# A change to a kernel

A Trainium2 kernel in raw Bass. Each change is traced through the code before it is run; then its result is given, and at the end why.

## The inputs

From the reference program:

~~~python
kernel_name = 'mk_decoder_postln_d1_seqx_r8_5c6ec9'
~~~

The reference program's inputs, by name, type and shape:

~~~text
x: float32 [16, 64, 256]
ctx_1024: float32 [16, 64, 128]
L0_attn_Wq: float32 [256, 256]
L0_attn_Wk: float32 [256, 256]
L0_attn_Wv: float32 [256, 256]
L0_attn_Wo: float32 [256, 256]
L0_attn_Wbeta: float32 [256, 16]
L0_attn_ln_w: float32 [16, 16]
L0_attn_ln_b: float32 [16, 16]
L0_attn_Wg1: float32 [256, 16]
L0_attn_Wg2: float32 [16, 256]
L0_attn_norm_w: float32 [256]
L0_xattn_Wq: float32 [256, 2048]
L0_xattn_Wk: float32 [128, 2048]
L0_xattn_Wv: float32 [128, 2048]
L0_xattn_Wo: float32 [2048, 256]
L0_xattn_gq: float32 [128]
L0_xattn_gk: float32 [128]
L0_ffn_w_gate_up: float32 [1408, 256]
L0_ffn_w_down: float32 [256, 704]
~~~

## The kernel

This version passes the check below. Parts that the changes do not touch are left out, as marked.

~~~python
from contextlib import ExitStack
import concourse.bass as bass
from concourse import mybir
F32 = mybir.dt.float32
BF16 = mybir.dt.bfloat16
ALU = mybir.AluOpType
ACT = mybir.ActivationFunctionType
AX = mybir.AxisListType
P = 128
B, T, D = 16, 64, 256
H, DH, C = 16, 16, 16
NCH = T // C
KT = D // P
XH, XD, CD = 16, 128, 128
FF = 704
NT = B * T // P
CW = KT * B * C
G = KT * B
# ... lines 19 to 21 left out
FP = FF // 2
ROUND = 12582912.0
TTT_EPS, RMS_EPS, LN_EPS, Q_EPS = 1e-6, 1e-5, 1e-5, 1e-8
BANK = 512
GW = 2 * C + 32
NKU = 2 * XH
LT = NT - 1
KEY_PLACES = [(1, 2), (2, 2, 1, 1, 2, 1), (2, 2, 1, 1, 2, 1), (2, 3, 4, 2)]
def decoder_block(nc, x, ctx_in, Wq, Wk, Wv, Wo, Wbeta, ln_w, ln_b, Wg1, Wg2, norm_w,
                  XWq, XWk, XWv, XWo, gq, gk, w1_in, w2_in, out):
    stack = ExitStack()
    with stack:
        slab_words = 53200
        stack.enter_context(nc.sbuf_tensor("slab", [P, slab_words], F32))
        base = nc.sbuf_base - slab_words * 4
        cursor = [0]
        at_of = {}
        def place(name, words, dtype=F32, parts=P, over=None):
            n = words if dtype == F32 else words * 2
            if over:
                at_of[name] = at_of[over]
                return nc.alloc_sbuf_tensor_at(name, [parts, n], dtype, offset=base + at_of[over] * 4)
            at_of[name] = cursor[0]
            t = nc.alloc_sbuf_tensor_at(name, [parts, n], dtype, offset=base + cursor[0] * 4)
            cursor[0] += (words + 7) // 8 * 8
            assert cursor[0] <= slab_words, (name, cursor[0])
            return t
        ident = place("ident", P)
        ident_b = place("ident_b", P // 2, BF16)
        ones = place("ones", P)
        mask_h = place("mask_h", 32)
        tri = place("tri", C)
        eps_t = place("eps_t", 8)
        mhalf = place("mhalf", 16)
        gqs = place("gqs", 8)
        gks = place("gks", 8)
        ctx2 = place("ctx2", B * CD)
        mvo = place("mvo", XH * D)
        w1t = place("w1t", KT * FF, BF16)
        w2t = place("w2t", NK2 * D // 2, BF16)
        s1 = place("s1", 2 * FF)
        s2 = place("s2", D)
        wo = place("wo", KT * D)
        ogt = place("ogt", KT * B * T)
# ... lines 66 to 71 stand in the diff
        w2n = place("w2n", KT * FF)
        xwv = place("xwv", XH * XD)
        xwo = place("xwo", XH * D)
        assert cursor[0] <= kt_at + 6 * XH * P
        cursor[0] = kt_at + 6 * XH * P
        xt = place("xt", KT * B * T)
        xwvt = place("xwvt", XH * CD)
        assert cursor[0] <= after_kt
        cursor[0] = at_of["ctx2"] + G * (C + 32)
        ksq3 = place("ksq3", BANK)
        assert cursor[0] <= at_of["mvo"]
        cursor[0] = after_kt
        ak = place("ak", G * (C + 32), over="ctx2")
        ttt_at = cursor[0]
        at_of["kq"] = cursor[0]
        cursor[0] += NCH * G * 2 * C
        xn = place("xn", NT * D, over="kq")
        xwk = place("xwk", XH * XD)
        ctxt = place("ctxt", B * T)
        krow = place("krow", BANK, over="ctxt")
        pR = place("pR", NCH * CW)
        onehot = place("onehot", 64)
        kinv = place("kinv", P)
        idt_at = at_of["kinv"] - at_of["kq"]
        kqi = place("kqi", 2 * idt_at, over="kq")
        kq, idt = kqi[:, 0:NCH * G * 2 * C], kqi[:, idt_at:idt_at + 32]
        qbR = place("qbR", NCH * CW)
        sgR = place("sgR", NCH * CW)
        negeta = place("negeta", NCH * G)
        wR, wb, w2R = (place(n, KT * 32) for n in ("wR", "wb", "w2R"))
        nwc = place("nwc", KT * 32)
        chain_at = cursor[0]
# ... lines 104 to 109 left out
        wg2 = place("wg2", D)
        bgt = place("bgt", B * T)
        ss = place("ss", NCH * G)
        sd = place("sd", NCH * G)
        diag = place("diag", NW1 * P)
        w2q = place("w2q", KT * FF // 2, BF16)
        prelim_end = cursor[0]
        cursor[0] = chain_at
        khR, sq, gwx, xh = (place(n, w) for n, w in (("khR", CW), ("sq", CW), ("gwx", 2 * CW), ("xh", CW)))
        gw, gx = gwx[:, 0:CW], gwx[:, CW:2 * CW]
        dd = place("dd", CW, over="khR")
        uR = place("uR", CW, over="sq")
        us_ = place("us_", CW, over="gwx")
        ub = place("ub", 2 * CW)
        st = place("st", 2 * CW)
        sup = place("sup", CW)
        m12 = place("m12", 2 * G)
        m1, m2 = m12[:, 0:G], m12[:, G:2 * G]
        vs, sdc, rs, rn = (place(n, G) for n in ("vs", "sdc", "rs", "rn"))
        qhR, osq, oR = (place(n, CW) for n in ("qhR", "osq", "oR"))
        ovs, osd, ors = (place(n, G) for n in ("ovs", "osd", "ors"))
        cursor[0] = max(cursor[0], prelim_end)
        cursor[0] += 80
        kb = place("kb", 2 * CW)
# ... lines 134 to 139 stand in the diff
        ksq = (ksq0, ksq1, ksq2, ksq3)
        cursor[0] = at_of["wR"]
        rr = place("rr", D)
        assert cursor[0] <= chain_at
        cursor[0] = chain_at
        qt = place("qt", XH * P)
        pr = place("pr", 2 * XH * T)
        assert cursor[0] <= at_of["sup"]
        late = {}
        for n, w in (("pt", XH * T), ("x2", 3 * D), ("st6", 8), ("mv", 8), ("rstd", 8), ("am", 8), ("inv", 8),
                     ("sx", 8 * 3), ("sh", 16), ("qf", D), ("yd", D), ("x3", 2 * D)):
            late[n] = place(n, w)
        xq = place("xq", D // 2, BF16)
        xqt = place("xqt", KT * P // 2, BF16)
        hqt = place("hqt", NK2 * P // 2, BF16)
        rkb = place("rkb", 2 * XH * T)
        assert at_of["rkb"] == at_of["kb"] and XH * T == 2 * CW
        pt, x2, st6, mv, rstd, am, inv, sx, sh, qf, yd, x3 = late.values()
        cursor[0] = at_of["kq"] + NT * D
        x1t = place("x1t", 2 * KT * P)
        qsq = place("qsq", 2 * BANK)
        qsum = place("qsum", 2 * P)
        rw = place("rw", D)
        assert cursor[0] <= at_of["xwk"]
        cxp = place("cxp", XH * P)
        gs = place("gs", FF)
        assert cursor[0] <= at_of["pR"]
        xwq = []
        for n, at in enumerate((at_of["pR"], at_of["qbR"], at_of["sgR"], at_of["pR"] + KT * BANK)):
            cursor[0] = at
            xwq.append(place("xwq%d" % n, KT * BANK))
        cursor[0] = at_of["qbR"] + KT * BANK
        us = place("us", FF)
        assert cursor[0] <= at_of["sgR"]
        cursor[0] = at_of["sgR"] + KT * BANK
        sg = place("sg", FF)
        hq = place("hq", FF // 2, BF16)
        qraw_ss, rq, mx, sm, rsm = (place(n, XH) for n in ("qss", "rq", "mx", "sm", "rsm"))
        assert cursor[0] <= at_of["wR"]
        ps = stack.enter_context(nc.psum_tensor("ps", [P, 8 * BANK], F32))
        def bank(n, w=BANK, at=0):
            return ps[:, n * BANK + at:n * BANK + at + w]
        kroot = nc.dram_tensor("kroot", [2, B // 2, XH, T], F32).ap()
        kscale = nc.dram_tensor("kscale", [B, XH * T], F32).ap()
        sems = {}
        def sem(name):
            if name not in sems:
                sems[name] = stack.enter_context(nc.semaphore(name))
            return sems[name]
        def groups(ap, w):
            return ap.rearrange("p (g w) -> p g w", w=w)
        def spread(ap, n, w):
            return ap.rearrange("p (g o) -> p g o", o=1).broadcast_to([P, n, w])
        def per_feature(ap):
            return ap.rearrange("p (a o w) -> p a o w", o=1, w=32).broadcast_to([P, KT, B // 2, 32])
        def chunk4(ap):
# ... lines 196 to 201 stand in the diff
        def kq_half(t, c, hh):
            return kq_g[:, t, (c * KT + hh) * B:(c * KT + hh + 1) * B]
        def chunk_half(t, c, hh):
            return groups(t[:, (c * KT + hh) * B * C:(c * KT + hh + 1) * B * C], C)
        def feature_half(t, hh):
            return t[:, :].rearrange("p (c a b s) -> p a c b s", c=NCH, a=KT, b=B)[:, hh]
        EARLY = (slice(0, 2), slice(2, NT))
        def of_tiles(t, w, part):
            n = CW // KT // NT // w
            return t[:, 0:KT * NT * n * w].rearrange("p (a g w) -> p a g w", a=KT, w=w)[:, :, part.start * n:part.stop * n]
        def sums_of(t, part):
            return t[:, 0:G].rearrange("p (a g) -> p a g", a=KT)[:, :, 2 * part.start:2 * part.stop]
        def unit_of(n):
            return divmod(n, XH)
        jobs = []
        def job(kind, *key, by):
            jobs.append((kind, key, by))
        for n in range(4):
            job("xt", n, by="act" if n % 2 == 0 else "dve")
        for half in range(2):
            for hh in range(KT):
                job("k", hh, half, by="dve")
        for kind, by in (("q", "act"), ("v", "act")):
# ... lines 225 to 253 left out
        def pipeline():
            for i in range(-2, LT):
                yield i, i >= 0, i >= 1, i >= 2, i >= 3, i >= -1, i + 2 < NT
# ... lines 257 to 296 left out
        def _(sp):
            def load(dst, src, name):
                sp.dma_start(dst, src).then_inc(sem("ld_" + name), 16)
# ... lines 300 to 310 left out
            for j in range(4):
                src = ln_w.rearrange("h e -> (h e)").rearrange("(o a j w) -> o j a w", o=1, j=4, w=32)[:, j]
                load(wR[32 * j:32 * j + 32, :].rearrange("p (a w) -> p a w", w=32), src.broadcast_to([32, KT, 32]), "vec")
# ... lines 314 to 347 left out
            def load_xwq(qn):
                load(xwq[qn][:, :].rearrange("p (k n) -> p k n", k=KT),
                     XWq[:, qn * BANK:(qn + 1) * BANK].rearrange("(k p) n -> p k n", p=P), "xwq%d" % qn)
# ... lines 351 to 368 left out
            for i in range(NT + 3):
                if i >= 3:
                    t = i - 3
                    sp.wait_ge(sem("x3_ready"), t + 1)
                    sp.dma_start(o[t * P:(t + 1) * P, :], x3[:, (t % 2) * D:(t % 2 + 1) * D]).then_inc(sem("stored%d" % (t % 2)), 16)
                if i + 2 < NT:
                    scale_rows(i + 2)
            sp.wait_ge(sem("stored0"), 16 * (NT // 2))
            sp.wait_ge(sem("stored1"), 16 * (NT // 2))
        @block.tensor
        def _(pe):
            mm = nc.tensor.matmul
            def wait(pair):
                pe.wait_ge(*pair)
            def open_job(kind, *key):
                n = index_of[(kind, key)]
                if n >= 8:
                    wait(emptied_by(bank_left(n)))
                return job_banks[n]
            def done(ins):
                ins.then_inc(sem("job_done"), 1)
            def tiles(h):
                for g in range(h * B, (h + 1) * B):
                    for j in range(4):
# ... lines 393 to 401 stand in the diff
                              kq[part, col:col + C], start=True, stop=True)
                last.then_inc(sem("a_done"), 1)
            def with_identity(part, col):
                gap = idt_at - col
# ... lines 406 to 412 stand in the diff
                    if c < NCH - 1:
                        out, moving = ps[part, g * GW:(g + 1) * GW], with_identity(part, col)
                    else:
                        out, moving = ps[part, g * GW:g * GW + 2 * C], kq[part, col:col + 2 * C]
                    last = mm(out, st[part, g * 32:(g + 1) * 32], moving, start=g % (BANK // GW) == 0, stop=False,
                              skip_group_check=True)
                last.then_inc(sem("kh_done"), 1)
            def own_terms(c, h):
                pe.wait_ge(sem("at_ready"), c + 1)
                pe.wait_ge(sem("kbr_ready"), c + 1)
                pe.wait_ge(sem("ub_ready"), 4 * (2 * c + h + 1))
                w = C + 32 if c < NCH - 1 else C
                for g, j, part in tiles(h):
                    last = mm(ps[part, g * GW + C:g * GW + C + w], ub[part, g * 32:(g + 1) * 32],
                              ak[part, g * (C + 32):g * (C + 32) + w],
                              start=c == 0 and g % (BANK // GW) == 0, stop=True, skip_group_check=True)
                last.then_inc(sem("mg_done"), 1)
            pe.wait_ge(sem("consts"), 2)
            for n in range(4):
                half, kt_ = n // 2, n % 2
                if kt_ == 0:
                    pe.wait_ge(sem("ld_x%d" % half), 64)
                bk = open_job("xt", n)
                for t in range(4):
# ... lines 437 to 439 left out
            def projected(kind, w, hh, half):
                bk = open_job(kind, hh, half)
                for k in range(KT):
                    last = mm(bank(bk), w[:, k * D + hh * P:k * D + (hh + 1) * P],
                              xt[:, k * B * T + half * BANK:k * B * T + (half + 1) * BANK], start=k == 0, stop=k == KT - 1)
# ... lines 445 to 457 left out
            for half in range(2):
                bk = open_job("beta", half)
                for k in range(KT):
                    last = mm(bank(bk), wbg[:, k * P:(k + 1) * P],
                              xt[:, k * B * T + half * BANK:k * B * T + (half + 1) * BANK], start=k == 0, stop=k == KT - 1)
# ... lines 463 to 472 left out
            for hh in range(KT):
                for half in range(2):
                    bk = open_job("gate", hh, half)
                    done(mm(bank(bk), wg2[:, hh * P:(hh + 1) * P], bgt[:, half * BANK:(half + 1) * BANK], start=True, stop=True))
# ... lines 477 to 486 left out
            for n in range(3):
                bk = open_job("s1", n)
                w = min(BANK, NW1 * P - n * BANK)
                last = mm(bank(bk, w), ones[:, :], diag[:, n * BANK:n * BANK + w], start=True, stop=True)
# ... lines 491 to 503 left out
            for n in range(8):
                bk = open_job("mvo", n)
                for t in range(2):
                    h = n * 2 + t
                    last = mm(bank(bk, D, t * D), xwvt[:, h * CD:(h + 1) * CD], xwo[:, h * D:(h + 1) * D], start=True, stop=True)
# ... lines 509 to 515 left out
            done(mm(bank(bk, D), ones[:, :], diag[:, 0:D], start=True, stop=True))
# ... lines 517 to 529 left out
            def warm(bk, n):
                for _ in range(n):
                    mm(bank(bk), ident_b[:, :], w1t[:, 0:BANK], start=True, stop=True)
            def key_sum(n):
                half, h = unit_of(n)
                rows = slice(32 * (h % 4), 32 * (h % 4) + 32)
# ... lines 536 to 539 left out
                mm(bank(5)[rows, :], onehot[:, at:at + 32], ksq[n % 4][:, :], start=n < 4, stop=n >= NKU - 4,
                   skip_group_check=True).then_inc(sem("k_summed"), 1)
            def key_unit(n):
                if n == 0:
                    pe.wait_ge(sem("ld_xwk"), 16)
                if n < NKU:
# ... lines 546 to 548 left out
                    mm(bank(6 + n % 2), xwk[:, h * XD:(h + 1) * XD], ctxt[:, half * BANK:(half + 1) * BANK], start=True, stop=True)\
# ... lines 550 to 579 left out
            def open_turn(kind, i, n=0):
# ... lines 581 to 585 left out
                elif bk < 2:
                    pe.wait_ge(sem("q_copied"), 4 * NT)
                    pe.wait_ge(sem("q_squared"), 4 * NT)
                elif bk < 6:
                    pe.wait_ge(sem("s_read"), NT)
# ... lines 591 to 593 left out
            def q_quarter(i, qn):
# ... lines 595 to 602 left out
                for t in range(4):
                    for k in range(KT):
                        last = mm(bank(n % 2, P, t * P), xwq[qn][:, k * BANK + t * P:k * BANK + (t + 1) * P],
# ... lines 606 to 612 left out
            def square_sums(i, half):
                bk = open_tp("qsum", i, half)
                for j in range(2):
                    n = 4 * i + 2 * half + j
                    pe.wait_ge(sem("q_squared"), n + 1)
                    for t in range(4):
                        last = mm(ps[32 * t:32 * t + 32, bk * BANK:bk * BANK + P], onehot[:, 31 - j:63 - j],
                                  qsq[:, j * BANK + t * P:j * BANK + (t + 1) * P], start=j == 0, stop=j == 1)
                last.then_inc(sem("tp_done"), 1)
            def sums_by_token(i):
# ... lines 623 to 625 left out
                for half in range(2):
                    last = mm(bank(bk, XH // 2, half * XH // 2), qsum[:, half * P:(half + 1) * P], pick, start=True, stop=True)
                last.then_inc(sem("tp_done"), 1)
            def p_transpose(i):
                pe.wait_ge(sem("p_ready"), i + 1)
                for n in range(2):
                    bk = open_tp("pt", i, n)
                    for t in range(4):
                        col = (i % 2) * XH * T + (n * 4 + t) * P
                        last = nc.tensor.transpose(bank(bk, P, t * P), pr[:, col:col + P], ident[:, :])
                    last.then_inc(sem("tp_done"), 1)
            def scores(i, heads):
# ... lines 638 to 640 left out
                for h in heads:
                    for b2 in range(2):
                        last = mm(ps[b2 * T:(b2 + 1) * T, 4 * BANK + h * T:4 * BANK + (h + 1) * T],
# ... lines 644 to 647 left out
            def context_sum(i, n):
# ... lines 649 to 654 left out
                rows = slice(odd * T, odd * T + T)
                b = 2 * i + b2
                turn_done(mm(bank(bk), ctx2[rows, b * CD:(b + 1) * CD],
                             pt[rows, :].rearrange("p (h q) -> p h q", q=P)[:, :, b2 * T:(b2 + 1) * T], start=True, stop=True))
            def attention_out(i, heads):
                for h in heads:
# ... lines 661 to 663 left out
                    last = mm(bank(turn_banks[turn_of[("y", i, 0)]], D), context_of(i)[:, h * P:(h + 1) * P],
# ... lines 665 to 674 left out
            def gate_up(i, pieces):
                pe.wait_ge(sem("tp_evac"), tp_of[("xqt", i, 0)] + 1)
                for n in pieces:
                    bk = open_turn("gu", i, n)
                    col = (n % 2) * FF + (n // 2) * FP
                    for k in range(KT):
                        last = mm(bank(bk, FP), xqt[:, k * P:(k + 1) * P], w1t[:, k * 2 * FF + col:k * 2 * FF + col + FP],
# ... lines 682 to 691 left out
            def ffn_down(i):
                pe.wait_ge(sem("tp_evac"), tp_of[("hqt", i, 0)] + 1)
                bk = open_turn("down", i)
                for k in range(NK2):
                    w = P if k < NK2 - 1 else FFL
                    last = mm(bank(bk, D), hqt[0:w, k * P:(k + 1) * P], w2t[0:w, k * D:(k + 1) * D], start=k == 0, stop=k == NK2 - 1)
                turn_done(last)
            def ttt_out(i):
# ... lines 700 to 703 left out
                for k in range(KT):
                    last = mm(bank(bk, D), ogt[:, k * B * T + i * P:k * B * T + (i + 1) * P], wo[:, k * D:(k + 1) * D],
# ... lines 706 to 817 left out
        def _(act):
# ... lines 819 to 834 left out
            for n in range(0, 4, 2):
                bk = job_at("xt", n)
                emptied(A(xt_view(n), bank(bk).rearrange("p (b c s) -> p b c s", b=B, c=2), ACT.Copy))
            for hh in range(KT):
                for half in range(2):
                    bk = job_at("q", hh, half)
                    o = kq[:, :].rearrange("p (c a b t s) -> p c a t b s", c=NCH, a=KT, b=B, t=2)
                    for c in range(2):
                        ins = A(o[:, half * 2 + c, hh, 1], bank(bk, CW // 2, c * (CW // 2)).rearrange("p (b s) -> p b s", s=C), ACT.Silu)
                    emptied(ins)
            act.wait_ge(sem("k_sumsq"), 1)
            act.wait_ge(sem("consts"), 2)
            A(sd[:, :], ss[:, :], ACT.Sqrt, bias=eps_t[:, 0:1], scale=1.0).then_inc(sem("k_root"), 1)
            def chunk_halves(t, hh, half):
                return t[:, half * 2 * CW:(half + 1) * 2 * CW].rearrange("p (c a w) -> p c a w", c=2, a=KT)[:, :, hh]
            act.wait_ge(sem("wb_ready"), 2)
            for hh in range(KT):
                for half in range(2):
                    bk = job_at("v", hh, half)
                    emptied(A(chunk_halves(qbR, hh, half), bank(bk).rearrange("p (c w) -> p c w", c=2), ACT.Identity,
                              bias=wb[:, 3 * KT + hh:3 * KT + hh + 1], scale=wb[:, 2 * KT + hh:2 * KT + hh + 1]))
            for half in range(2):
                bk = job_at("beta", half)
                A(bgt[:, half * BANK:(half + 1) * BANK], bank(bk), ACT.Copy).then_inc(sem("bg_copied"), 1)
            for half in range(2):
                bk = job_at("beta", half)
                emptied(A(tmp1[:, half * BANK:(half + 1) * BANK], bank(bk), ACT.Sigmoid))
# ... lines 862 to 870 stand in the diff
                      ACT.Copy, scale=mask_of(h)).then_inc(sem("kb_ready"), 1)
            act.wait_ge(sem("ld_gain"), 32)
            act.wait_ge(sem("ld_nw"), 16 * KT)
            act.wait_ge(sem("ld_wo"), 16)
            for k in range(KT):
                A(wo[:, k * D:(k + 1) * D], wo[:, k * D:(k + 1) * D], ACT.Copy, scale=nwc[:, k:k + 1]).then_inc(sem("wo_scaled"), 1)
# ... lines 877 to 883 stand in the diff
            for hh in range(KT):
                for half in range(2):
                    bk = job_at("gate", hh, half)
                    emptied(A(chunk_halves(tmp1, hh, half), bank(bk).rearrange("p (c w) -> p c w", c=2), ACT.Sigmoid))
            for n in range(4):
                bk = job_at("xwvt", n)
                emptied(A(xwvt[:, n * BANK:(n + 1) * BANK], bank(bk), ACT.Copy))
            for n in range(3):
                bk = job_at("s1", n)
                w = min(BANK, NW1 * P - n * BANK)
                emptied(A(s1[:, n * BANK:n * BANK + w], bank(bk, w), ACT.Copy))
            for n in range(4):
                bk = job_at("w1t", n)
                k, part = n // 2, n % 2
                lo, hi = (0, 6) if part == 0 else (6, NW1)
                emptied(A(w1t[:, (k * NW1 + lo) * P:(k * NW1 + hi) * P], bank(bk).bitcast(BF16)[:, 0:(hi - lo) * P], ACT.Copy))
            k_blocks(1)
            for n in range(8):
                bk = job_at("mvo", n)
                emptied(A(mvo[:, n * BANK:(n + 1) * BANK], bank(bk), ACT.Copy))
            bk = job_at("s2", 0)
            emptied(A(s2[:, :], bank(bk, D), ACT.Copy))
            bk = job_at("w2t", 0)
            emptied(A(w2t[:, 0:3 * D], bank(bk).bitcast(BF16)[:, 0:3 * D], ACT.Copy))
            bk = job_at("w2t", 1)
            A(w2t[:, 3 * D:5 * D], bank(bk).bitcast(BF16)[:, 0:2 * D], ACT.Copy)
            emptied(A(w2t[0:FFL, 5 * D:6 * D], bank(bk)[0:FFL, :].bitcast(BF16)[:, 2 * D:3 * D], ACT.Copy))
            act.wait_ge(sem("q_terms"), KT * NCH)
            for hh in range(KT):
                o = feature_half(tmp1, hh)
                A(o, o, ACT.Copy, scale=wb[:, hh:hh + 1]).then_inc(sem("g_scaled"), 1)
            def key_unit(n):
                if n < NKU:
# ... lines 917 to 922 left out
                    A(o, bank(6 + n % 2).rearrange("p (i t) -> p i t", t=P), ACT.Copy, scale=gks[:, 1:2]).then_inc(sem("key_emptied"), 1)
                if n in (XH + 1, NKU):
# ... lines 925 to 928 left out
                    A(krow[:, :], bank(5), ACT.Sqrt, bias=eps_t[:, 1:2], scale=1.0 / XD).then_inc(sem("k_rooted"), 1)
            def root_of(src, dst, ready, n, done):
                act.wait_ge(sem(ready), n)
                A(dst, src, ACT.Sqrt, bias=eps_t[:, 0:1], scale=1.0 / DH).then_inc(sem(done), 1)
            def state_root(c, h):
                own = slice(h * B, (h + 1) * B)
# ... lines 935 to 944 left out
                A(of_tiles((osq, st)[n], 32, part), of_tiles(oR, 32, part), ACT.Square).then_inc(sem("o_squared"), 1)
            def gated_part_root(n):
                part = EARLY[n]
                act.wait_ge(sem("ovs_ready"), 2 * NCH - 2 + n)
                A(sums_of(osd, part), sums_of(ovs, part), ACT.Sqrt, bias=eps_t[:, 0:1], scale=1.0 / DH).then_inc(sem("osd_ready"), 1)
            def output_root(n):
                root_of(ovs[:, :], osd[:, :], "ovs_ready", n, "osd_ready")
            def last_root(n):
                part = EARLY[n // 2]
                act.wait_ge(sem("last_sums"), n + 1)
                A(sums_of(sdc, part), sums_of(vs, part), ACT.Sqrt, bias=eps_t[:, 0:1], scale=1.0 / DH).then_inc(sem("last_sd"), 1)
            units = iter(range(NKU + 1))
            def keys(n):
                for _ in range(n):
                    key_unit(next(units))
            keys(KEY_PLACES[0][0])
            A(eps_t[:, 2:3], eps_t[:, 1:2], ACT.Sqrt)
            keys(KEY_PLACES[0][1])
            for c in range(1, NCH):
                places = KEY_PLACES[c]
                state_root(c, 0)
                if c >= 2:
                    output_root(2 * c - 2)
# ... lines 968 to 977 stand in the diff
                if c < NCH - 1:
                    gated_square(c - 1)
                    keys(places[-1])
            gated_part_square(0)
            last_root(0)
            gated_part_root(0)
            keys(1)
            last_root(1)
            keys(places[-1] - 1)
            last_root(2)
            gated_part_square(1)
            def turn(kind, i, n=0):
                at = turn_of[(kind, i, n)]
                act.wait_ge(sem("turn_done"), at + 1)
                return turn_banks[at]
            def freed(ins):
                ins.then_inc(sem("turn_act"), 1)
            def q_copy(i, qn):
                n = 4 * i + qn
                act.wait_ge(sem("q_done"), n + 1)
                if qn == 0 and i >= 1:
                    act.wait_ge(sem("sc_done"), i)
                A(qt[:, qn * BANK:(qn + 1) * BANK], bank(n % 2), ACT.Copy).then_inc(sem("q_copied"), 1)
            def q_square(i, qn):
# ... lines 1002 to 1005 left out
                A(qsq[:, (n % 2) * BANK:(n % 2 + 1) * BANK], bank(n % 2), ACT.Square).then_inc(sem("q_squared"), 1)
# ... lines 1007 to 1009 left out
            def tp_out(kind, i, n=0):
                at = tp_of[(kind, i, n)]
                src = bank(2 + at % 2)
                act.wait_ge(sem("tp_done"), at + 1)
                if kind == "qsum":
                    ins = A(qsum[:, n * P:(n + 1) * P], src[:, 0:P], ACT.Copy)
                elif kind == "qss":
                    if i >= 1:
                        act.wait_ge(sem("rq_ready"), i)
                    if 1 <= i < LT:
                        ins = A(qraw_ss[:, :], src[:, 0:XH], ACT.Copy)
                    else:
                        ins = A(qraw_ss[:, :], src[:, 0:XH], ACT.Sqrt, bias=eps_t[:, 1:2], scale=1.0 / XD)
                elif kind == "pt":
                    ins = A(pt[:, n * BANK:(n + 1) * BANK], src, ACT.Copy)
                elif kind == "xqt":
                    ins = A(xqt[:, :], src.bitcast(BF16)[:, 0:KT * P], ACT.Copy)
                elif kind == "hqt":
                    o = src.bitcast(BF16)
                    A(hqt[:, 0:(NK2 - 1) * P], o[:, 0:(NK2 - 1) * P], ACT.Copy)
                    ins = A(hqt[0:FFL, (NK2 - 1) * P:NK2 * P], o[0:FFL, (NK2 - 1) * P:NK2 * P], ACT.Copy)
                else:
                    if i >= 2:
                        act.wait_ge(sem("q_done"), 4 * (i - 2) + 4)
                    ins = A(x1t[:, (i % 2) * D:(i % 2 + 1) * D], src[:, 0:D], ACT.Copy)
                ins.then_inc(sem("tp_evac"), 1)
            def context_out(i, n):
                b2, odd = n // 2, n % 2
                bk = turn("cp", i, n)
                if n == 0 and i == LT:
                    act.wait_ge(sem("sc_done"), NT)
# ... lines 1041 to 1043 left out
                freed(A(o, bank(bk).rearrange("p (h q) -> p h q", q=T), ACT.Copy))
# ... lines 1045 to 1047 left out
            def exp_p(i):
                act.wait_ge(sem("z_ready"), i + 1)
                z = pr[:, (i % 2) * XH * T:(i % 2 + 1) * XH * T]
                A(z, z, ACT.Exp, scale=XD ** -0.5).then_inc(sem("e_ready"), 1)
            def silu(i, n):
                act.wait_ge(*turn_emptied("gu", i, 2 * n))
                A(sg[:, n * FP:(n + 1) * FP], gs[:, n * FP:(n + 1) * FP], ACT.Silu, scale=sx[:, 8 * (i % 3):8 * (i % 3) + 1])\
# ... lines 1055 to 1136 left out
            norm_root(3 * NT - 2)
# ... lines 1138 to 1143 left out
            norm_root(3 * NT)
        @block.vector
        def _(dve):
# ... lines 1147 to 1152 left out
            def emptied(ins):
                ins.then_inc(sem("prep_dve"), 1)
            def job_at(kind, *key):
                n = index_of[(kind, key)]
                dve.wait_ge(sem("job_done"), n + 1)
                return job_banks[n]
            ffn_weights = {"w1": (w1n, NW1, D, w1q, slice(0, NW1)), "w2": (w2n, KT, FF, w2q, slice(NW1, NW1 + KT))}
            def weights_scale(name):
                src, n, w, q, at = ffn_weights[name]
                dve.wait_ge(sem("ld_" + name), 16)
                step(V.tensor_reduce(winv[:, at], groups(src[:, 0:n * w], w), AX.X, ALU.max, apply_absolute_value=True))
                step(V.tensor_scalar(wsc[:, at], winv[:, at], 1.0 / 127.0, Q_EPS, ALU.mult, ALU.max))
                V.reciprocal(winv[:, at], wsc[:, at]).then_inc(sem(name + "_scale"), 1)
            def weights_rounded(name):
                src, n, w, q, at = ffn_weights[name]
                dve.wait_ge(sem(name + "_scaled"), 1)
                V.tensor_scalar(q[:, 0:n * w], src[:, 0:n * w], ROUND, ROUND, ALU.add, ALU.subtract).then_inc(sem(name + "q_ready"), 1)
            for n in range(1, 4, 2):
                bk = job_at("xt", n)
                half, k = n // 2, n % 2
                o = xt[:, k * B * T:(k + 1) * B * T].rearrange("p (c b s) -> p b c s", c=NCH, b=B)[:, :, half * 2:half * 2 + 2]
                emptied(V.tensor_copy(o, bank(bk).rearrange("p (b c s) -> p b c s", b=B, c=2)))
            def row_major(t, hh, half):
# ... lines 1176 to 1181 stand in the diff
            for half in range(2):
                for hh in range(KT):
                    bk = job_at("k", hh, half)
                    emptied(V.transpose(row_major(kR, hh, half), bank(bk).rearrange("p (c w) -> p c w", c=2)))
            nk = sum(1 for j in jobs[:index_of[("k", (1, 1))] + 1] if j[2] == "dve")
            dve.wait_ge(sem("prep_dve"), nk)
            step(V.tensor_tensor(tmp1[:, :], kR[:, :], kR[:, :], ALU.mult))
            V.tensor_reduce(ss[:, :], groups(tmp1[:, :], DH), AX.X, ALU.add).then_inc(sem("k_sumsq"), 1)
            dve.wait_ge(sem("ld_wb"), 16)
            dve.wait_ge(sem("ld_wg"), 16)
            for k in range(KT):
                o = wbg[:, k * P:(k + 1) * P].rearrange("p (m r a) -> p m r a", r=DH // KT, a=KT)
                V.tensor_copy(o, wbeta[:, k * H:(k + 1) * H].rearrange("p (a m o) -> p m o a", a=KT, o=1)
                              .broadcast_to([P, H // KT, DH // KT, KT])).then_inc(sem("wbg_ready"), 1)
                dve.wait_ge(sem("wbg_ready"), 2 * k + 1)
                V.tensor_copy(o[:, :, 1], wg1[:, k * DH:(k + 1) * DH].rearrange("p (m a) -> p m a", a=KT)).then_inc(sem("wbg_ready"), 1)
            dve.wait_ge(sem("k_sumsq"), 1)
            weights_scale("w1")
            weights_scale("w2")
            dve.wait_ge(sem("k_root"), 1)
            step(V.reciprocal(ss[:, :], sd[:, :]))
            V.tensor_tensor(groups(kR[:, :], DH), groups(kR[:, :], DH), spread(ss[:, :], NCH * G, DH), ALU.mult)\
                .then_inc(sem("k_rows"), 1)
            dve.wait_ge(sem("k_rows"), 1)
            V.transpose(kq_g[:, 0], kR[:, :]).then_inc(sem("k_feat"), 1)
# ... lines 1207 to 1214 left out
            def p_rows(c):
                for hh in range(KT):
                    o = chunk_half(qbR, c, hh)
                    V.scalar_tensor_tensor(out=o, in0=kq_half(0, c, hh), scalar=wb[:, hh:hh + 1], in1=o,
                                           op0=ALU.mult, op1=ALU.add).then_inc(sem("p_feat"), 1)
                dve.wait_ge(sem("p_feat"), KT * (c + 1))
                own = slice(c * CW, (c + 1) * CW)
                V.transpose(pR[:, own], qbR[:, own]).then_inc(sem("p_rows"), 1)
            p_rows(0)
            ak_g = groups(ak[:, :], C + 32)
            def kb_rows(c):
                dve.wait_ge(sem("kb_ready"), 2 * (c + 1))
# ... lines 1227 to 1230 left out
                V.transpose(ak_g[:, :, C:C + 32], groups(kb[:, :], 32)).then_inc(sem("kbr_ready"), 1)
            def a_masked(c):
                dve.wait_ge(sem("a_done"), 2 * (c + 1))
                m = tri[:, :].rearrange("p (o s) -> p o s", o=1).broadcast_to([P, G, C])
                V.tensor_tensor(ak_g[:, :, 0:C], groups(bank(4), C), m, ALU.mult).then_inc(sem("at_ready"), 1)
            def half_bank(h, lo, hi):
                return ps[:, h * B * GW:(h + 1) * B * GW].rearrange("p (g w) -> p g w", w=GW)[:, :, lo:hi]
# ... lines 1238 to 1241 left out
            def state_read(c, h):
                dve.wait_ge(sem("kh_done"), 2 * (c - 1) + h + 1)
                step(V.transpose(half_of(khR, h, C), half_bank(h, 0, C)))
                step(V.tensor_tensor(half(sq, h), half(khR, h), half(khR, h), ALU.mult))
                V.tensor_reduce(half(vs, h, B), groups(half(sq, h), DH), AX.X, ALU.add).then_inc(sem("vs_ready"), 1)
            def chain(c, h):
                at = c * CW + h * CW // 2
                p = pR[:, at:at + CW // 2]
                ne = negeta[:, c * G + h * B:c * G + (h + 1) * B]
                gwx_h = half(gwx, h, CW)
                gw, gx = gwx_h[:, 0:CW // 2], gwx_h[:, CW // 2:CW]
                m12_h = half(m12, h, G)
                m1, m2 = m12_h[:, 0:B], m12_h[:, B:G]
# ... lines 1255 to 1260 left out
                step(V.tensor_tensor(gw, gw, p, ALU.add))
                step(V.tensor_tensor(gx, gw, x, ALU.mult))
                V.tensor_tensor(n, r, ne, ALU.mult)
                step(V.tensor_reduce(m12_h, groups(gwx_h, DH), AX.X, ALU.add))
                step(V.scalar_tensor_tensor(out=groups(d, DH), in0=spread(m1, B, DH), scalar=-1.0 / DH,
                                            in1=groups(gw, DH), op0=ALU.mult, op1=ALU.add))
                step(V.tensor_tensor(groups(gx, DH), groups(x, DH), spread(m2, B, DH), ALU.mult))
                step(V.scalar_tensor_tensor(out=d, in0=gx, scalar=-1.0 / DH, in1=d, op0=ALU.mult, op1=ALU.add))
                step(V.tensor_tensor(groups(u, DH), groups(d, DH), spread(n, B, DH), ALU.mult))
                V.stream_shuffle(usw, u, [(n + C) % 32 for n in range(32)]).then_inc(sem("u_swapped"), 1)
                dve.wait_ge(sem("mg_done"), 2 * (c - 1) + h + 1)
                u_blocks(c, h)
            def ub_part(h, m, odd):
                o = half(ub, h, CW).rearrange("p (m o h e) -> p o h m e", o=2, h=2, e=DH)[:, odd, m]
                src = half(uR if m == odd else us_, h).rearrange("p (m h e) -> p h m e", h=2, e=DH)[:, m]
                V.tensor_scalar(o, src, mask_of(m), None, ALU.mult).then_inc(sem("ub_ready"), 1)
# ... lines 1277 to 1287 left out
            def first_chains():
# ... lines 1289 to 1292 left out
                n = both_halves(lambda h: V.tensor_reduce(m12[:, h * G:h * G + B], p_half(h), AX.X, ALU.add))
                both_halves(lambda h: V.tensor_scalar(half(rn, h, B), negeta[:, h * B:(h + 1) * B], TTT_EPS ** -0.5, None, ALU.mult))
                dve.wait_ge(sem("dve_step"), n)
                n = both_halves(lambda h: V.scalar_tensor_tensor(out=groups(half(dd, h), DH), in0=spread(m12[:, h * G:h * G + B], B, DH),
                                                                 scalar=-1.0 / DH, in1=p_half(h), op0=ALU.mult, op1=ALU.add))
# ... lines 1298 to 1301 left out
                for h in range(2):
                    V.stream_shuffle(half(us_, h), half(uR, h), [(n + C) % 32 for n in range(32)]).then_inc(sem("u_swapped"), 1)
                for h in range(2):
                    u_blocks(0, h)
            def output_terms():
                dve.wait_ge(sem("prep_act"), emptied_by(index_of[("gate", (1, 1))])[1])
                for hh in range(KT):
                    for c in range(NCH):
                        V.scalar_tensor_tensor(out=chunk_half(sgR, c, hh), in0=kq_half(1, c, hh), scalar=wb[:, KT + hh:KT + hh + 1],
                                               in1=chunk_half(tmp1, c, hh), op0=ALU.add, op1=ALU.mult).then_inc(sem("q_terms"), 1)
# ... lines 1312 to 1317 left out
            def after_own_terms(c, h):
                dve.wait_ge(sem("mg_done"), 2 * c + h + 1)
                V.transpose(half_of(qhR, h, C), half_bank(h, C, 2 * C)).then_inc(sem("qh_read"), 1)
                if c < NCH - 1:
                    own = slice(h * CW, (h + 1) * CW)
                    dve.wait_ge(sem("qh_read"), 2 * c + h + 1)
                    V.transpose(groups(st[:, own], 32), half_bank(h, 2 * C, GW)).then_inc(sem("s_ready"), 1)
            def output_sums(n):
                dve.wait_ge(sem("o_squared"), n)
                V.tensor_reduce(ovs[:, :], groups(osq[:, :], DH), AX.X, ALU.add).then_inc(sem("ovs_ready"), 1)
# ... lines 1328 to 1331 left out
            def mean_square(x):
                step(V.tensor_tensor(osq[:, :], x, x, ALU.mult))
                V.tensor_reduce(ovs[:, :], groups(osq[:, :], DH), AX.X, ALU.add).then_inc(sem("ovs_ready"), 1)
            def out_normed():
                step(V.tensor_tensor(groups(oR[:, :], DH), groups(qhR[:, :], DH), spread(ors[:, :], G, DH), ALU.mult))
            def out_gated(c):
                own = slice(c * CW, (c + 1) * CW)
                dve.wait_ge(sem("out_terms"), 2)
                step(V.tensor_tensor(oR[:, :], oR[:, :], sgR[:, own], ALU.mult))
                V.tensor_tensor(oR[:, :], oR[:, :], qbR[:, own], ALU.add).then_inc(sem("og_ready"), 1)
                dve.wait_ge(sem("og_ready"), c + 1)
            def out_c(c):
                step(V.tensor_tensor(groups(oR[:, :], DH), groups(oR[:, :], DH), spread(ors[:, :], G, DH), ALU.mult))
# ... lines 1345 to 1348 left out
            def gated_part(n):
                part, own = EARLY[n], slice((NCH - 2) * CW, (NCH - 1) * CW)
# ... lines 1351 to 1353 left out
                V.tensor_tensor(o, o, of_tiles(qbR[:, own], 32, part), ALU.add).then_inc(sem("og_ready"), 1)
# ... lines 1355 to 1394 left out
            def gated_sums(n):
                part = EARLY[n]
                dve.wait_ge(sem("o_squared"), 2 * NCH - 2 + n)
                V.tensor_reduce(sums_of(ovs, part), of_tiles((osq, st)[n], DH, part), AX.X, ALU.add).then_inc(sem("ovs_ready"), 1)
# ... lines 1399 to 1407 left out
            def last_square(src, n):
                part = EARLY[n // 2]
                x = of_tiles(src, DH, part)
                step(V.tensor_tensor(of_tiles(xh, DH, part), x, x, ALU.mult))
                V.tensor_reduce(sums_of(vs, part), of_tiles(xh, DH, part), AX.X, ALU.add).then_inc(sem("last_sums"), 1)
            def last_scale(src, n):
# ... lines 1414 to 1418 left out
                step(V.tensor_tensor(of_tiles(sup, DH, part), of_tiles(src, DH, part), r, ALU.mult))
            def last_gate(n):
                part, own = EARLY[n // 2], slice((NCH - 1) * CW, NCH * CW)
# ... lines 1422 to 1424 left out
                step(V.tensor_tensor(o, o, of_tiles(qbR[:, own], 32, part), ALU.add))
# ... lines 1426 to 1447 left out
            def norm_stats(src):
                step(V.bn_stats(st6[:, 0:6], src))
# ... lines 1450 to 1454 left out
            def norm_apply(dst, src):
                dve.wait_ge(sem("rstd_ready"), norms[0])
                return V.tensor_scalar(dst, src, mv[:, 0:1], rstd[:, 0:1], ALU.subtract, ALU.mult)
            def absmax(src, col=0):
                return V.tensor_reduce(am[:, col:col + 1], src, AX.X, ALU.max, apply_absolute_value=True)
            def rounded(dst, src, scale_to, col=0):
                step(V.tensor_scalar(scale_to, am[:, col:col + 1], 1.0 / 127.0, Q_EPS, ALU.mult, ALU.max))
                step(V.reciprocal(inv[:, col:col + 1], scale_to))
                step(V.tensor_scalar(dst[0], src, inv[:, col:col + 1], ROUND, ALU.mult, ALU.add))
                return V.tensor_scalar(dst[1], dst[0], ROUND, None, ALU.subtract)
            def quantise(dst, src, scale_to):
                step(absmax(src))
                return rounded(dst, src, scale_to)
            def sh_of(t):
                return sh[:, 8 * (t % 2):8 * (t % 2) + 1]
            def x3_stats(t):
                step(V.scalar_tensor_tensor(out=rr[:, :], in0=yd[:, :], scalar=sh_of(t), in1=x2[:, (t % 3) * D:(t % 3 + 1) * D],
                                            op0=ALU.mult, op1=ALU.add))
# ... lines 1473 to 1498 left out
            def scores_out(i):
                z = z_of(i)
                s = ps[:, 4 * BANK:6 * BANK]
# ... lines 1502 to 1507 left out
                step(V.tensor_reduce(mx[:, :], groups(z, T), AX.X, ALU.max))
# ... lines 1509 to 1516 left out
            def p_sums(i):
                dve.wait_ge(sem("e_ready"), i + 1)
                step(V.tensor_reduce(sm[:, :], groups(z_of(i), T), AX.X, ALU.add))
# ... lines 1520 to 1524 left out
            def y_stats(t):
                bk = turn("y", t)
                freed(V.tensor_tensor(rr[:, :], bank(bk, D), xn[:, t * D:(t + 1) * D], ALU.add), "y", t)
# ... lines 1528 to 1537 left out
            for i, cur, prev, last2, last3, nxt, nxt2 in pipeline():
# ... lines 1539 to 1546 left out
                if nxt2:
                    bk = turn("wo", i + 2)
                    freed(V.tensor_tensor(rw[:, :], bank(bk, D), xn[:, (i + 2) * D:(i + 3) * D], ALU.add), "wo", i + 2)
# ... lines 1550 to 1609 left out
            dve.wait_ge(sem("hq_ready"), NT - 1)
# ... lines 1611 to 1624 left out
        def _(pool):
# ... lines 1626 to 1641 left out
            step(GP.memset(kb[:, 0:2 * P], 1.0))
            o = kb[:, 0:P].rearrange("p (j h s) -> p j h s", j=4, h=2)
            step(GP.affine_select(out=o, in_=o, compare_op=ALU.is_ge, fill=0.0, base=0,
                                  pattern=[[-32, 4], [-16, 2], [0, C]], channel_multiplier=1))
            step(GP.affine_select(out=o, in_=o, compare_op=ALU.is_ge, fill=0.0, base=C - 1,
                                  pattern=[[32, 4], [16, 2], [0, C]], channel_multiplier=-1))
            o = kb[:, P:2 * P].rearrange("p (m c) -> p m c", c=C)
            step(GP.affine_select(out=o, in_=o, compare_op=ALU.is_ge, fill=0.0, base=0,
                                  pattern=[[-16, 8], [0, C]], channel_multiplier=1))
            step(GP.affine_select(out=o, in_=o, compare_op=ALU.is_ge, fill=0.0, base=0,
                                  pattern=[[16, 8], [1, C]], channel_multiplier=-1))
# ... lines 1653 to 1671 left out
            def inverse_root():
                norms[0] += 1
                pool.wait_ge(sem("var_ready"), norms[0])
                step(GP.tensor_scalar(rstd[:, 1:2], mv[:, 1:2], LN_EPS, None, ALU.add))
                GP.tensor_tensor(rstd[:, 0:1], rstd[:, 1:2], mhalf[:, 0:1], ALU.pow).then_inc(sem("rstd_ready"), 1)
            pool.wait_ge(sem("o_feat"), NCH)
            for i, cur, prev, last2, last3, nxt, nxt2 in pipeline():
# ... lines 1679 to 1684 left out
                if cur and i > 0:
                    z = pr[:, (i % 2) * XH * T:(i % 2 + 1) * XH * T]
                    pool.wait_ge(sem("tp_evac"), tp_of[("qss", i, 0)] + 1)
                    step(GP.tensor_scalar(rq[:, :], qraw_ss[:, :], 1.0 / XD, RMS_EPS, ALU.mult, ALU.add))
# ... lines 1689 to 1724 left out
~~~

## The check

Each version is built for the chip and then run in the instruction-level simulator with its race detector on. The run must end, and the outputs must be finite and agree with the reference within bounds. A version can fail by a data race, a semaphore race, a deadlock, NaN or inf, wrong values, a read of memory that it has not written, or a refusal by the build. The simulator fills memory that was never written with NaN and refuses most reads of bytes that still belong to an earlier tile. The race detector takes semaphore waits and drains, with what follows from them, as order. Queue order serves between TensorE's matmuls and transposes, except in the row-tile case below; on another engine it does not order a compute instruction's write after an earlier compute instruction's read, whatever the distance. It also counts as data races, when nothing orders them, two engines on one PSUM bank and 32-partition quadrant, reads included; two matmuls from different row tiles of one tiling mode into one bank and quadrant; and two Pool instructions in which different Q7 cores both read or both write the same 16 partitions, the cores being counted from each operand's start partition. A wait on an engine's compute instruction covers its earlier compute instructions. Most reads of SBUF or PSUM bytes last written under another tensor's name are refused, padding included.

## Change 1, to the kernel above

~~~diff
--- before.py
+++ after.py
@@ -66,6 +66,8 @@
         kt_at = cursor[0]
         kt = place("kt", XH * B * T)
         after_kt = cursor[0]
+        cursor[0] = kt_at + (NT - 2) * XH * P
+        kbq = place("kbq", 2 * XH * P)
         cursor[0] = kt_at
         w1n = place("w1n", NW1 * D)
         w1q = place("w1q", NW1 * D // 2, BF16)
@@ -134,6 +136,7 @@
         wsc = place("wsc", 16)
         winv = place("winv", 16)
         ksq0, ksq1 = (place(n, BANK) for n in ("ksq0", "ksq1"))
+        mask_q = place("mask_q", 4 * C)
         cursor[0] = at_of["ors"] + G
         ksq2 = place("ksq2", BANK)
         assert cursor[0] <= at_of["kb"]
@@ -196,6 +199,7 @@
             return ap.rearrange("p (a b w) -> p a b w", a=KT, w=32)
         def half_feature(ap, h):
             return ap[:, h * 32:(h + 1) * 32].rearrange("p (o w) -> p o w", o=1).broadcast_to([P, B // 2, 32])
+        kbq_f = kbq[:, :].rearrange("p (f x) -> p f x", f=2)[:, :, XH * P // 2:XH * P]
         def mask_of(h):
             return mask_h[:, h * C:h * C + 1]
         kq_g = kq[:, :].rearrange("p (g t s) -> p t g s", t=2, s=C)
@@ -393,9 +397,21 @@
                         yield g, j, slice(32 * j, 32 * j + 32)
             def scores_ttt(c, h):
                 if h == 0:
-                    pe.wait_ge(sem("kb_ready"), 2 * (c + 1))
+                    if c < 2:
+                        pe.wait_ge(sem("kb_ready"), 2 * (c + 1))
+                    else:
+                        pe.wait_ge(sem("kbq_ready"), 4 * (c - 1))
                     if c >= 1:
                         pe.wait_ge(sem("at_ready"), c)
+                if c >= 2:
+                    for g in range(B):
+                        for part in (slice(0, 64), slice(64, P)):
+                            col = ((c * G + h * B + g) * 2 + 1) * C
+                            out = 4 * BANK + (h * B + g) * C
+                            last = mm(ps[part, out:out + C], kbq_f[part, h, g * 64:(g + 1) * 64],
+                                      kq[part, col:col + C], start=True, stop=True)
+                    last.then_inc(sem("a_done"), 1)
+                    return
                 for g, j, part in tiles(h):
                     col = ((c * G + g) * 2 + 1) * C
                     last = mm(ps[part, 4 * BANK + g * C:4 * BANK + (g + 1) * C], kb[part, g * 32:(g + 1) * 32],
@@ -406,7 +422,7 @@
                 return kqi[part, col:col + 2 * gap].rearrange("p (t x) -> p t x", x=gap)[:, :, 0:32]
             def state_products(c, h):
                 if c == 1 and h == 0:
-                    pe.wait_ge(sem("masks"), 3)
+                    pe.wait_ge(sem("masks"), 4)
                 pe.wait_ge(sem("s_ready"), 2 * (c - 1) + h + 1)
                 for g, j, part in tiles(h):
                     col = (c * G + g) * 2 * C
@@ -862,9 +878,17 @@
             for n in range(2):
                 bk = job_at("ctxt", n)
                 emptied(A(ctxt[:, n * BANK:(n + 1) * BANK], bank(bk), ACT.Copy))
+            def k_quads(c):
+                act.wait_ge(sem("masks"), 4)
+                if c >= 3:
+                    act.wait_ge(sem("a_done"), 2 * c)
+                src = kq_g[:, 0, c * G:(c + 1) * G].rearrange("p (f g) s -> p f g s", f=2)
+                for r in range(4):
+                    A(kbq_f.rearrange("p f (g r s) -> p r f g s", r=4, s=C)[:, r], src, ACT.Copy,
+                      scale=mask_q[:, r * C:r * C + 1]).then_inc(sem("kbq_ready"), 1)
             def k_blocks(c):
                 if c >= 1:
-                    act.wait_ge(sem("a_done"), 2 * c)
+                    act.wait_ge(sem("a_done"), min(2 * c, 4))
                     act.wait_ge(sem("kbr_ready"), c)
                 for h in range(2):
                     A(kb[:, :].rearrange("p (g h s) -> p h g s", h=2, s=C)[:, h], kq_g[:, 0, c * G:(c + 1) * G],
@@ -877,7 +901,7 @@
             A(gks[:, 1:2], gks[:, 0:1], ACT.Copy, scale=gqs[:, 0:1]).then_inc(sem("gains"), 1)
             act.wait_ge(sem("gains"), 1)
             act.wait_ge(sem("consts"), 2)
-            act.wait_ge(sem("masks"), 3)
+            act.wait_ge(sem("masks"), 4)
             act.wait_ge(sem("k_feat"), 1)
             k_blocks(0)
             act.wait_ge(sem("tmp_free"), 1)
@@ -968,10 +992,12 @@
                 output_square(c - 1)
                 keys(places[0])
                 if c < NCH - 1:
-                    k_blocks(c + 1)
+                    k_quads(c + 1)
                 keys(places[1])
                 output_root(2 * c - 1)
                 state_root(c, 1)
+                if c < NCH - 1:
+                    k_blocks(c + 1)
                 for n in places[2:-2]:
                     keys(n)
                 keys(places[-2])
@@ -1176,6 +1202,7 @@
                 return t[:, half * 2 * CW:(half + 1) * 2 * CW].rearrange("p (c a w) -> p c a w", c=2, a=KT)[:, :, hh]
             dve.wait_ge(sem("mask_parts"), 1)
             V.tensor_reduce(mask_h[:, :], kb[:, 0:P].rearrange("p (j w) -> p w j", w=32), AX.X, ALU.add).then_inc(sem("masks"), 1)
+            V.tensor_reduce(mask_q[:, :], kb[:, 0:P].rearrange("p (j w) -> p w j", w=4 * C), AX.X, ALU.add).then_inc(sem("masks"), 1)
             dve.wait_ge(sem("consts"), 2)
             V.tensor_reduce(idt[:, :], ident[:, :].rearrange("p (j w) -> p w j", w=32), AX.X, ALU.add).then_inc(sem("masks"), 1)
             V.tensor_reduce(tri[:, :], kb[:, P:2 * P].rearrange("p (j w) -> p w j", w=C), AX.X, ALU.add).then_inc(sem("masks"), 1)
~~~

### Trace

1. Hunks in order.
- Placement: `kbq` (2*XH*P = 4096 words) at kt_at + 6*2048, inside `kt`; the cursor then returns to kt_at.
- `mask_q`, 64 words, after `ksq1`.
- `kbq_f`: the upper 1024 words of each 2048-word half of `kbq`.
- `scores_ttt`: for c >= 2 it waits on `kbq_ready` and issues 64-row matmuls into bank 4.
- `state_products`: `masks` 3 becomes 4.
- New ACT routine `k_quads`; the `a_done` wait of `k_blocks` becomes min(2c, 4).
- ACT `masks` 3 becomes 4.
- ACT loop: `k_quads(c+1)` takes the old place, and `k_blocks(c+1)` moves behind `state_root(c, 1)`.
- DVE: one more reduce, into `mask_q`, incrementing `masks`.

2. Does `mask_q` fit, and does a later buffer cover it? The assert `at_of["rkb"] == at_of["kb"]` lets kb be computed from the late buffers. ctx2 starts at 408, kt_at is 12952 and after_kt 29336. Adding kq 4096, xwk 2048, ctxt 1024, pR 2048, onehot 64, kinv 128, qbR and sgR 4096, negeta 128 and four of 64 gives chain_at 43224. Then qt and pr (4096), the late dict (2896), xq 128, xqt 128 and hqt 384 give kb = 50856. `wsc` is at 51880, `ksq0` at 51912, `ksq1` at 52424 to 52936, and `mask_q` at 52936 to 53000. The limit is 53200, so 200 words (800 bytes) remain. `rkb` has 2048 words and ends at 52904, below `mask_q`. The placement holds.

3. What else uses the bytes of `kbq_f`? They are kt+13312..14336 and kt+15360..16384. `xt` covers 12288..14336, so its k = 1 half is overlapped; `xwvt` covers 14336..16384, so its heads 8 to 15 are. The buffers w1n to xwo total 11776 words and stay below 12288. The first write is `k_quads(2)`, in ACT's c = 1 trip. Before that ACT runs `emptied(A(mvo...))` for n = 0..7 behind `job_done`, so the mvo matmuls that read `xwvt` are complete, and the earlier projections that read `xt` with them. The old readers are closed by that wait.

4. When does `kt` claim those bytes? A key unit (half, h) writes four token tiles of one head, `p (i t)`; the destination `o` is in a left-out line, but the asserts around tile 6 fit a tile-major layout of 2048 words per tile. The kbq bytes are then tiles 6 and 7, heads 8 to 15, units 24 and up. Counts per ACT chunk: 3 (units 0-2), 9 (3-11), 9 (12-20), then c = 3: 2 (21, 22), 3 (23, 24, 25). Units 16 to 23 write only heads 0 to 7, in the lower 1024 words of tiles 6 and 7, which `kbq_f` skips. Unit 24 comes after `state_root(3, 0)` and waits for its own key matmul; a wait on PE covers PE's earlier instructions. The PE placement of `scores_ttt(3, ...)` relative to key unit 24 is left out. Its `kbq_ready` 8 is reached in ACT's c = 2 trip and its `at_ready` 3 is chunk 2's, so chunk 2's place is natural. Nothing printed contradicts the order.

5. Reuse of `kbq` between chunks: `k_quads(3)` waits `a_done` 6. PE raises it by 2 per chunk, so 6 means the chunk 0, 1 and 2 scores are complete. `k_quads(2)` has no earlier `kbq` reader. PE waits 4*(c-1): 4 for c = 2 and 8 for c = 3, against four increments per call. The h = 1 call follows h = 0, and each r writes both f halves. These counts agree.

6. Are the values right? `kb[:, 0:P]` is 1 where p//16 equals col//16. Reducing with w = 64 over j = 2 gives mask_q[p, w] = 1 when (p//16) % 4 == w//16. `scale=mask_q[:, r*C:r*C+1]` therefore keeps 16-row block r of each 64-row half. The destination p r f g s has 2*16*16 elements per r; the source `(f g) s` has 32 groups of 16. Both have three free dims. The matmul for g = 0, part 0:64 takes stationary [64, 64] and moving [64, 16]; output row 16r+s is head r's key s against the query, the row that the 32-wide form gives at 32j+16h+s. For c = 3, h = 1, g = 15: col = ((96+16+15)*2+1)*16 = 4080, ending at 4096, the end of kq; out = 4*512+31*16, ending at 512 in the bank. Every element of a read block is written under the name `kbq`, zeros included.

7. PSUM and tiling: the row tile at 0 writes quadrants 0 and 1, and the one at 64 writes quadrants 2 and 3. No quadrant gets two row tiles. The Trainium skill's page "PSUM — Partial Sum Buffer" says that a start clears bits over the bank for the quadrants written, not data; each product is single with start=True, so no sum is lost. Reuse of bank 4 after 32-row tiles or DVE's read is ordered by `at_ready` >= c, which is kept. M = 64 in fp32 with start partitions 0 and 64 is legal.

8. Does the moved `k_blocks(c+1)` deadlock? DVE `kb_rows(c+1)` waits `kb_ready` 2(c+2), now raised only after ACT's `state_root(c, 1)`. That root needs `state_read(c, 1)` on DVE. Could DVE place `kb_rows(c+1)` first? It overwrites `ak_g[:, :, C:C+32]` for all groups, which `own_terms(c, 1)` reads; that needs `ub_ready` from `chain(c, 1)`, which needs the root. In a version free of races, `kb_rows(c+1)` must come behind it, and `output_root(2c-1)`, ahead of that root on ACT, likewise. No cycle arises.

9. Is `min(2*c, 4)` too weak? For c = 3, PE reads `kb` only in chunks 0 and 1, covered by `a_done` 4. DVE reads are covered by `kbr_ready` 3. For c = 2 the wait is 4, as before. `kb` is safe.

10. The `masks` count: mask_h 1, mask_q 2, idt 3, tri 4, all from DVE. ACT waits 4 before it overwrites `kb`, covering the new read of `kb`, and again in `k_quads`. PE waits 4 before `with_identity` reads idt. DVE reads tri in `a_masked`, behind `a_done`, behind `kb_ready`, behind ACT's wait for 4, so tri is covered even if an unseen DVE wait kept the value 3.

11. Later reads of `kq`: `k_blocks(3)` reads chunk 3, words 3072 to 4096. `xn` covers words 0 to 2048, chunks 0 and 1, so its load does not meet the moved read. x1t, qsq, qsum and rw are written in the attention phase, which follows `kb_ready` and `kbr_ready` through the chunk 3 work.

12. Weighing: no fault was found. The riskiest new access is PE's read of `kbq` in chunk 3 against key unit 24's write into `kt`; what closes it is the key unit's wait on its own matmul, with the scores ahead on PE, whose exact order is unseen. Second is the moved `k_blocks`, closed by the single `ak` buffer. The forecast is that the version passes.

Verdict before the run: it passes the check (chance of passing: 84 in 100).

### Result

The version passed the check. It also gave the right result on a Trainium2 chip.

## Why change 1 passed

A near version deadlocked:

~~~text
DeadlockException: Deadlock detected!
simulate(): machine quiescent with 7 timeline(s) still parked — deadlock:
  Core 0: PE waits for ACT, ACT waits for PE.
  Core 0: PE is stuck at I-579 (EventSemaphore, just before kernel.py:417): kb_ready (Sem145) is 2 and must be >= 4. ACT I-3551 (Activation, kernel.py:894) would add 1, but comes 1 instruction after I-3550, where ACT is stuck; 5 more instructions would add to it.
  Core 0: ACT is stuck at I-3550 (EventSemaphore, just before kernel.py:894): a_done (Sem146) is 2 and must be >= 4. PE I-643 (Matmult, kernel.py:417) would add 1, but comes 64 instructions after I-579, where PE is stuck; 5 more instructions would add to it.
[cut]
~~~

From that version to this one:

~~~diff
--- before.py
+++ after.py
@@ -889,5 +889,5 @@
             def k_blocks(c):
                 if c >= 1:
-                    act.wait_ge(sem("a_done"), 4)
+                    act.wait_ge(sem("a_done"), min(2 * c, 4))
                     act.wait_ge(sem("kbr_ready"), c)
                 for h in range(2):
~~~

The easiest place to break is the changed wait in `k_blocks`, `act.wait_ge(sem("a_done"), min(2 * c, 4))`. PE reads `kb` only in chunks 0 and 1, so `a_done` 4 is the most that any refill needs. For c = 1 the value is 2: chunk 0's scores are complete, and ACT fills `kb` for chunk 1. That raises `kb_ready` to 4, which `scores_ttt(1, 0)` awaits before PE can raise `a_done` to 3 and 4. For c = 2 the value is 4, and for c = 3 it stays 4, where the old `2 * c` gave 6.

The near version had the constant 4 for every c >= 1. Its message shows the circle: PE at I-579 with `kb_ready` 2 and needing 4, ACT at I-3550 with `a_done` 2 and needing 4. ACT's I-3551 is the instruction right behind its wait, while PE's first increment, I-643, is the end of chunk 1's 64 matmuls of h = 0. Each waits for what the other issues later.

The rule comes from the code and the message: a refill may wait only for readers that do not themselves need the refill. That chunk 3's reuse of `kbq` and `kt` is ordered rests partly on left-out lines; the simulator run found no race there, and the chip run gave the right result.

The trace in hindsight. The forecast was right. Step 9 came closest to the deciding line: it checked `min(2*c, 4)` for being too weak at c = 2 and c = 3, and both hold. It never took c = 1, where the value must not exceed 2 and where the near version stopped; step 8 looked for a cycle only in the moved call. Step 4 rested on left-out lines for the destination `o` and for PE's order of chunk 3 scores against unit 24. Step 8 took DVE's order from "a version free of races", a guess. The result settles both doubts for the simulator. Recounted: `mask_q` ends at 53000 of 53200, `kb` starts at 50856, and unit 24 falls in the c = 3 trip.

To carry over. When a wait on a buffer's readers is capped because later chunks read another buffer, evaluate it for every loop value, the first included: too low lets a refill overtake a reader, too high waits for a reader that needs this very refill.
